# A change to a kernel

A Trainium2 kernel in raw Bass. Each change is traced through the code before it is run; then its result is given, and at the end why.

## The inputs

From the reference program:

~~~python
kernel_name = 'mk_flamingo_gated_d2_seqx_r4_4aa9a5'
~~~

The reference program's inputs, by name, type and shape:

~~~text
x: float32 [16, 256, 256]
ctx_768: float32 [16, 256, 192]
mask_BxS2_bk0: bool [16, 256]
g_xattn: float32 [2]
g_ffn: float32 [2]
L0_xattn_ln_x_g: float32 [192]
L0_xattn_ln_x_b: float32 [192]
L0_xattn_ln_l_g: float32 [256]
L0_xattn_ln_l_b: float32 [256]
L0_xattn_qn_g: float32 [64]
L0_xattn_kn_g: float32 [64]
L0_xattn_Wq: float32 [256, 256]
L0_xattn_Wkv: float32 [512, 192]
L0_xattn_Wlkv: float32 [512, 256]
L0_xattn_Wo: float32 [256, 256]
L0_xattn_bo: float32 [256]
L0_ffn_Wg: float32 [8, 256]
L0_ffn_W1: float32 [8, 352, 256]
L0_ffn_W2: float32 [8, 352, 256]
L0_ffn_W3: float32 [8, 256, 352]
L0_ffn_Ws1: float32 [352, 256]
L0_ffn_Ws2: float32 [352, 256]
L0_ffn_Ws3: float32 [256, 352]
L1_xattn_Wq: float32 [256, 256]
L1_xattn_bq: float32 [256]
L1_xattn_Wk: float32 [192, 256]
L1_xattn_bk: float32 [256]
L1_xattn_Wv: float32 [192, 256]
L1_xattn_bv: float32 [256]
L1_ffn_w_red: float32 [256, 16]
L1_ffn_wg: float32 [8, 16]
L1_ffn_W1: float32 [8, 256, 512]
L1_ffn_b1: float32 [8, 512]
L1_ffn_W2: float32 [8, 512, 256]
L1_ffn_b2: float32 [8, 256]
~~~

## The kernel

This version passes the check below. Parts that the changes do not touch are left out, as marked.

~~~python
import itertools
import numpy as np
import concourse.bass as bass
from concourse import mybir
from contextlib import ExitStack
F32 = mybir.dt.float32
F16 = mybir.dt.float16
I32 = mybir.dt.int32
U8 = mybir.dt.uint8
ALU = mybir.AluOpType
ACT = mybir.ActivationFunctionType
AX = mybir.AxisListType
ds = bass.ds
P = 128
B, S, C = 16, 256, 256
DC = 192
H, D = 4, 64
T = S // P
# ... lines 19 to 36 left out
EARLY1, HEAD1, FULL_FROM = 16, 15, B - 5
# ... lines 38 to 40 left out
class Chain:
    def __init__(self, eng, sem, base=0):
        self.eng, self.sem, self.base, self.n = eng, sem, base, 0
    def link(self, ins):
        self.mark(ins)
        self.wait()
    def mark(self, ins):
        self.n += 1
        ins.then_inc(self.sem, 1)
    def wait(self):
        self.eng.wait_ge(self.sem, self.base + self.n)
# ... lines 52 to 58 left out
def program(nc, a, out):
    root = ExitStack()
    with root:
        def sb(name, shape, dt=F32, ctx=root):
            return ctx.enter_context(nc.sbuf_tensor(name, shape, dt))
        def sem(name, ctx=root):
            return ctx.enter_context(nc.semaphore(name))
        def dram(name, shape, dt=F32):
# ... lines 67 to 71 left out
        g["XR"] = sb("residual", [P, NT, C])
# ... lines 73 to 78 left out
        g["mhalf"] = sb("minus_half", [P, 32])
        g["epst"] = sb("eps_tile", [P, 4])
# ... lines 81 to 104 left out
def on_left(nc, ctx):
    return lambda name, shape, dt=F32: ctx.enter_context(nc.sbuf_tensor(name, shape, dt))
def on_right(nc, ctx):
    return lambda name, shape, dt=F32: ctx.enter_context(nc.sbuf_tensor(name, shape, dt, side="right"))
def phase_constants(nc, a, g):
    with ExitStack() as c:
        sem = lambda n: phase_semaphore(nc, g, n)
        filled, chosen, gates_in, gates_done = sem("c_filled"), sem("c_chosen"), sem("c_gates_in"), sem("c_gates_done")
        graw = c.enter_context(nc.sbuf_tensor("gates_raw", [P, 4], F32))
        with nc.Block() as block:
# ... lines 115 to 123 left out
            def _(v):
                v.memset(g["ones"][:], 1.0)
                v.memset(g["mhalf"][:], -0.5)
                v.memset(g["epst"][:], EPS)
# ... lines 128 to 139 left out
            def _(pool):
                pool.memset(g["ident"][:], 0.0).then_inc(chosen, 1)
                pool.memset(g["triu"][:], 1.0).then_inc(chosen, 1)
                pool.wait_ge(chosen, 2)
# ... lines 144 to 147 left out
class Weights:
# ... lines 149 to 170 left out
    def high(self, act, j, q):
        loads = 1 + len(self.second[q])
        act.wait_ge(self.landed[q], (j - q) * (8 * loads) + 16 * loads)
        act.sem_inc(self.g["carried_a"], 1)
        for stage, rows, width, high, _, at in self.pieces(j, q):
            ins = act.activation(high[0:rows, ds(at, width)], stage, ACT.Copy, scale=WSCALE)
        ins.then_inc(self.high_done, 1)
    def low(self, v, j, q):
        v.wait_ge(self.high_done, j + 1)
        for stage, rows, width, high, low, at in self.pieces(j, q):
            ins = v.scalar_tensor_tensor(low[0:rows, ds(at, width)], stage, WSCALE, high[0:rows, ds(at, width)], ALU.mult, ALU.subtract)
        ins.then_inc(self.low_done, 1)
class NextWeights:
# ... lines 184 to 196 left out
    def load(self, eng, i, q):
        if not isinstance(i, int) or i >= 4:
            eng.wait_ge(self.low_done, i - 2)
            eng.sem_inc(self.g["carried_a"], 1)
# ... lines 201 to 205 left out
    def high(self, act, i, q):
        high, _, at = self.place(i, q)
        act.wait_ge(self.landed[q], (i - q) * 4 + 16)
        act.sem_inc(self.g["carried_a"], 1)
        act.activation(high[:, ds(at, C)], self.stage[q][:], ACT.Copy, scale=WSCALE).then_inc(self.high_done, 1)
    def low(self, v, i, q):
        high, low, at = self.place(i, q)
        v.wait_ge(self.high_done, i + 1)
        v.scalar_tensor_tensor(low[:, ds(at, C)], self.stage[q][:], WSCALE, high[:, ds(at, C)], ALU.mult, ALU.subtract).then_inc(self.low_done, 1)
def count(value):
    return max(value, 0) if isinstance(value, int) else value
def within(i, n):
    return not isinstance(i, int) or 0 <= i < n
def over_batches(eng, first, step, last=B - 3, peeled=4, stop=B + 2):
# ... lines 220 to 227 left out
class Route:
    def __init__(self, nc, g, take, tag, K, SL, PR, RUN, rows, wg):
        self.nc, self.g, self.K, self.SL, self.PR, self.RUN, self.rows, self.wg = nc, g, K, SL, PR, RUN, rows, wg
        sb = lambda n, s, d=F32: take(f"{tag}_{n}", s, d)
        sem = lambda n: phase_semaphore(nc, g, f"{tag}_{n}")
        self.mv = sb("mean_var", [P, T, 2])
        self.st = sb("stats", [P, T, 6])
        self.rstd = sb("rstd", [P, T])
# ... lines 236 to 249 left out
        self.zrow = [sb(f"z_halves{p}", [P, T, rows.shape[1]]) for p in range(2)]
        halves = lambda p: [self.zrow[p][:, t, 0:C].bitcast(F16) for t in range(T)]
        self.zhalf = [halves(p) for p in range(2)]
        self.zT = sb("z_cols", [P, KC, S])
        self.stats_ready = sem("stats_ready")
        self.rstd_ready = sem("rstd_ready")
        self.z_ready = sem("z_ready")
        self.z_turned = sem("z_turned")
        self.z_high, self.z_low = sem("z_high"), sem("z_low")
# ... lines 259 to 271 left out
        self.stored = [sem(f"stored{p}") for p in range(2)]
        self.step = sem("route_step")
        self.stat_step = sem("route_stat_step")
# ... lines 275 to 282 stand in the diff
        ch.wait()
        pool.sem_inc(self.rstd_ready, 1)
    def vector_stats(self, v, n, x):
        ch = Chain(v, self.stat_step, n * T)
        v.sem_inc(self.g["carried_v"], 1)
        for t in range(T):
            ch.mark(v.bn_stats(self.st[:, t, :], x[:, t, :]))
        ch.wait()
        v.sem_inc(self.g["carried_v"], 1)
        for t in range(T):
            ins = v.bn_aggr(self.mv[:, t, :], self.st[:, t, :])
        ins.then_inc(self.stats_ready, 1)
    def vector_z(self, v, n, x):
        v.wait_ge(self.rstd_ready, n + 1)
        v.wait_ge(self.z_turned, count(n))
        v.wait_ge(self.z_low, count(n))
        for t in range(T):
            ins = v.tensor_scalar(self.z[:, t, :], x[:, t, :], self.mv[:, t, 0:1], self.rstd[:, t:t + 1], ALU.subtract, ALU.mult)
        ins.then_inc(self.z_ready, 1)
    def act_z_high(self, act, n, p, shared):
# ... lines 303 to 306 left out
        for t in range(T):
            ins = act.activation(self.zhalf[p][t][:, 0:C], self.z[:, t, :], ACT.Copy)
        ins.then_inc(self.z_high, 1)
    def pool_z_low(self, pool, n, p):
# ... lines 311 to 316 stand in the diff
        for k in range(KC):
            for t in range(T):
                ins = pe.transpose(bank[:, k, t * P:(t + 1) * P], self.z[:, t, k * P:(k + 1) * P], self.g["ident"][:])
# ... lines 320 to 341 left out
    def vector_choose(self, v, n, p, logits, beside=None):
        ch = Chain(v, self.step, n * self.steps)
        bc = lambda x: x.unsqueeze(2).to_broadcast([P, T, E])
        def link(ins):
            ch.mark(ins)
            if beside:
                beside(ch.n - 1)
            ch.wait()
        v.wait_ge(self.logits_ready, n + 1)
        link(v.tensor_copy(self.L[:], logits))
        v.sem_inc(self.logits_copied, 1)
        src = self.L
        for k in range(self.K):
# ... lines 355 to 359 left out
            if k == 0 and self.K == 2:
                link(v.scalar_tensor_tensor(self.work[:], self.oh[0][:], -BIG, self.L[:], ALU.mult, ALU.add))
                src = self.work
        if self.K == 2:
            ch.link(v.tensor_tensor(self.A[:], self.oh[0][:], self.oh[1][:], ALU.add))
        else:
            link(v.tensor_copy(self.A[:], self.oh[0][:]))
        v.sem_inc(self.assigned_ready, 1)
        ch.mark(v.tensor_tensor(self.d[:, :, 0:E], self.L[:], bc(self.m[0][:]), ALU.subtract))
        ch.mark(v.tensor_tensor(self.d[:, :, E], self.m[self.K - 1][:], self.m[0][:], ALU.subtract))
        ch.wait()
        v.sem_inc(self.shifted_ready, 1)
        assert ch.n == self.chosen_steps, ch.n
    def vector_slots(self, v, n, p, prefix, beside=None):
        ch = Chain(v, self.step, n * self.steps)
        ch.n = self.chosen_steps
        links = itertools.count()
        def link(ins):
            ch.mark(ins)
            if beside:
                beside(next(links))
            ch.wait()
        v.wait_ge(self.exp_ready, n + 1)
        link(v.tensor_reduce(self.sum[:], self.ex[:, :, 0:E], AX.X, ALU.add))
        link(v.reciprocal(self.sum[:], self.sum[:]))
        if self.K == 1:
            v.wait_ge(self.z_high, n + 1)
            ch.mark(v.tensor_scalar(self.zrow[p][:, :, SCALE], self.sum[:], self.g["gate"][:, 3:4], 1.0 / WSCALE, ALU.mult, ALU.mult))
            ch.mark(v.tensor_copy(self.zrow[p][:, :, NUMBER], self.number[:]))
            ch.mark(v.tensor_scalar(self.number[:], self.number[:], float(S), None, ALU.add))
# ... lines 390 to 393 left out
        link(v.tensor_tensor(self.pos[:], prefix[:, 0:T, :], self.RUN[:].unsqueeze(1).to_broadcast([P, T, E]), ALU.add))
        ch.mark(v.tensor_tensor(self.RUN[:], self.RUN[:], prefix[:, T, :], ALU.add))
        for k in range(self.K):
            link(v.tensor_tensor(self.eq[:], self.oh[k][:], self.pos[:], ALU.mult))
            if k == 0:
                v.sem_inc(self.prefix_read, 1)
            link(v.tensor_reduce(self.slf[:, :, k], self.eq[:], AX.X, ALU.add))
# ... lines 401 to 403 left out
        v.sem_inc(self.idx_ready, 1)
        assert ch.n == self.steps, ch.n
    def act_tokens(self, act, n, p):
        act.wait_ge(self.scattered[p], count((n - p) * (8 * T)))
        act.wait_ge(self.stats_ready, n + 1)
        act.sem_inc(self.g["carried_a"], 1)
        act.activation(self.zrow[p][:, :, TOKEN:TOKEN + C], self.g["XR"][:, ds(n * T, T), :], ACT.Copy).then_inc(self.tokens_copied, 1)
    def pool_scatter(self, pool, n, p):
        if self.K == 1:
            pool.wait_ge(self.tokens_copied, n + 1)
        pool.wait_ge(self.z_low, n + 1)
        pool.wait_ge(self.idx_ready, n + 1)
        pool.sem_inc(self.g["carried"], 1)
# ... lines 417 to 425 left out
class Table:
    def __init__(self, nc, g, layer, space, name, tiles=None, at=0, full=False, rest_of=None):
# ... lines 428 to 435 left out
        def take(*shape, dt=F32):
            size = int(np.prod(shape))
            z = next(z for z, (x, at) in enumerate(left) if at + size <= x.shape[1])
# ... lines 439 to 441 left out
            return x.rearrange("p (a b) -> p a b", b=shape[-1]) if len(shape) == 2 else x
        self.after, self.part, self.more = take(self.routed, E1), take(self.routed, E1), take(E, NT)
        self.tiota, self.tf, self.jiota, self.jf = take(tiles, dt=I32), take(tiles), take(NT, dt=I32), take(NT)
        self.cnt, self.scan, self.before, self.base, self.steps = take(E), take(E1), take(E1), take(E1), take(E1)
# ... lines 446 to 461 left out
    def vector_link(self, v, i):
        RUN, g, tiles, routed, E1 = self.RUN, self.g, self.tiles, self.routed, self.E1
        tf, jf, cnt, more, scan, before, base, steps = self.tf, self.jf, self.cnt, self.more, self.scan, self.before, self.base, self.steps
        after, part, row, ex = self.after, self.part, self.row, self.ex
# ... lines 466 to 468 left out
        if i == 0:
            self.chain = Chain(v, self.step)
        ch = self.chain
        ch.wait()
        if i == 0:
            if self.full:
                ch.mark(v.scalar_tensor_tensor(cnt, RUN[:], float(1 - P), self.start, ALU.add, ALU.subtract))
            else:
                ch.mark(v.tensor_copy(self.runi, RUN[:]))
                ch.mark(tt(cnt, RUN[:], self.start, ALU.subtract))
        elif i == 1:
            v.sem_inc(self.run_ready, 1)
            v.wait_ge(self.numbered, 6)
            ch.mark(tt(more, cnt.unsqueeze(2).to_broadcast([P, E, NT]), jf.unsqueeze(1).to_broadcast([P, E, NT]), ALU.is_gt))
        elif i == 2:
            ch.mark(v.tensor_reduce(before[:, 1:E1], more, AX.X, ALU.add))
        elif i == 3:
            ch.mark(tt(scan[:, 1:E1], before[:, 1:E1], before[:, 0:E], ALU.add))
        elif i == 4:
            ch.mark(tt(before[:, 2:E1], scan[:, 2:E1], scan[:, 0:E - 1], ALU.add))
        elif i == 5:
            ch.mark(tt(before[:, 5:E1], before[:, 5:E1], before[:, 1:5], ALU.add))
        elif i == 6:
            ch.mark(v.scalar_tensor_tensor(base, before, -float(P), base, ALU.mult, ALU.add))
            if self.full:
                ch.mark(v.tensor_scalar(self.taken, before, float(tiles), float(P), ALU.min, ALU.mult))
        elif i == 7:
            ch.mark(v.tensor_copy(steps[:, 0:1], base[:, 0:1]))
            ch.mark(tt(steps[:, 1:E1], base[:, 1:E1], base[:, 0:E], ALU.subtract))
            if self.full:
                ch.mark(tt(self.next_start, self.taken[:, 1:E1], self.taken[:, 0:E], ALU.subtract))
        elif i == 8:
            ch.mark(tt(after, tf[:, 0:routed].unsqueeze(2).to_broadcast(full), before.unsqueeze(1).to_broadcast(full), ALU.is_ge))
            if self.full:
                ch.mark(tt(self.next_start, self.next_start, self.start, ALU.add))
        elif i == 9:
            ch.mark(tt(part, after, steps.unsqueeze(1).to_broadcast(full), ALU.mult))
            ch.mark(v.tensor_reduce(ex[:, first:tiles], after[:, :, 1 - self.layer0:E], AX.X, ALU.add))
# ... lines 507 to 518 left out
        else:
            v.sem_inc(self.ready, 1)
# ... lines 521 to 524 left out
    def pad(self, eng, experts):
        eng.wait_ge(self.run_ready, 1)
        for e in experts:
            r = eng.value_load(self.runi[0:1, e:e + 1], min_val=e * REG, max_val=e * REG + NTOK)
            eng.dma_start(self.rows[ds(r, P), :], self.g["padding"][:, 0:self.rows.shape[1]]).then_inc(self.padded, 16)
    def finish(self, eng):
        eng.wait_ge(self.padded, 16 * E)
def phase_layer0(nc, a, g, l1):
    NS1 = DC - P
    with ExitStack() as c:
        attention = ExitStack()
        attention_right = on_right(nc, attention)
        sb = lambda n, s, d=F32: attention_right(f"a0_{n}", s, d)
# ... lines 538 to 543 left out
        rt = Route(nc, g, attention_right, "r0", 2, g["SL0"], g["PR0"], g["RUN0"], g["z0"], wg)
# ... lines 545 to 558 left out
        st, mv, r1, r2 = sb("stats", [P, 4, 6]), sb("mean_var", [P, 4, 2]), sb("rstd", [P, 4]), sb("rstd2", [P, 2])
# ... lines 560 to 584 left out
        last = B - 1
        consts_in, consts_ready, const_step = sem("consts_in"), sem("consts_ready"), sem("const_step")
        landed = [sem(f"landed{p}") for p in range(2)]
        s1_stats, s1_rstd, s1_norm, s1_turned, s1_cols = (sem(f"s1_{x}") for x in ("stats", "rstd", "norm", "turned", "cols"))
# ... lines 589 to 607 left out
        with nc.Block() as block:
            @block.sync
            def _(sp):
                def load(m, p):
                    sp.wait_ge(landed[p], count((m - p) * 16))
                    sp.dma_start(g["XR"][:, ds(m * T, T), :], a["x"][ds(m * S, S), :].rearrange("(t p) c -> p t c", p=P)).then_inc(landed[p], 16)
                    sp.wait_ge(s1_norm, count(m - 1))
                    sp.dma_start(cin[p][:], a["ctx"][ds(m * S, S), :].rearrange("(t p) c -> p t c", p=P)).then_inc(landed[p], 16)
                def store(m, p):
                    sp.wait_ge(rt.z_low, m + 1)
# ... lines 618 to 651 left out
            def _(pool):
                def rstd(m):
                    ch = Chain(pool, p1, m * P1)
                    pool.wait_ge(s1_stats, m + 1)
                    ch.link(pool.tensor_tensor(r1[:], mv[:, :, 1], g["epst"][:], ALU.add))
                    ch.link(pool.tensor_tensor(r1[:], r1[:], g["mhalf"][:, 0:4], ALU.pow))
                    ch.link(pool.tensor_tensor(r2[:], mv[:, 0:T, 1], r1[:, 0:T], ALU.mult))
                    ch.link(pool.tensor_tensor(r2[:], r2[:], r1[:, 0:T], ALU.mult))
                    ch.link(pool.tensor_tensor(r2[:], r2[:], g["epst"][:, 0:T], ALU.add))
                    ch.link(pool.tensor_tensor(r2[:], r2[:], g["mhalf"][:, 0:T], ALU.pow))
                    ch.link(pool.tensor_tensor(r1[:, 0:T], r1[:, 0:T], r2[:], ALU.mult))
                    pool.sem_inc(s1_rstd, 1)
                    assert ch.n == P1, ch.n
# ... lines 665 to 669 left out
                def q_scales(m):
                    pool.wait_ge(s1_qn, count(m))
                    pool.wait_ge(s1_ssq, m + 1)
                    pool.tensor_tensor(rq[:], ss[:, 0:8], g["mhalf"][:, 0:8], ALU.pow).then_inc(s1_rq, 1)
                def k_scales(m, p):
                    pool.wait_ge(exps, count(16 * (m - 1)))
                    pool.wait_ge(s1_ss, m + 1)
                    pool.tensor_tensor(rr[p][:], ss[:, 8:24], g["mhalf"][:, 0:16], ALU.pow).then_inc(s1_rr, 1)
# ... lines 678 to 697 left out
            def _(act):
# ... lines 699 to 735 left out
                def exps_of(m, p, i):
# ... lines 737 to 741 left out
                    act.sem_inc(g["carried_a"], 1)
# ... lines 743 to 751 left out
                def step(n, q):
                    core, front, tail = within(n, B), within(n + 1, B), within(n - 1, B)
# ... lines 754 to 789 left out
                    if isinstance(n, int) and n == -1:
                        act.wait_ge(consts_ready, 1)
# ... lines 792 to 816 left out
            def _(v):
                def split_weights():
                    for i, (w, halved) in enumerate(split):
                        v.wait_ge(w_high, i + 1)
                        v.scalar_tensor_tensor(halved[1], w, WSCALE, halved[0], ALU.mult, ALU.subtract).then_inc(w_low, 1)
                def constants():
# ... lines 823 to 838 left out
                    v.sem_inc(consts_ready, 3)
                chains = {}
                def pre_stats(m, p, i):
                    if i == 0:
                        chains["front"] = Chain(v, d0, m * D0)
                        v.wait_ge(landed[p], (m - p) * 16 + 32)
                        v.sem_inc(g["carried_v"], 1)
# ... lines 846 to 850 left out
                def pre_mean_var(m):
                    chains["front"].wait()
                    v.sem_inc(g["carried_v"], 1)
# ... lines 854 to 856 left out
                def pre_norm(m, p, i):
                    if i == 0:
                        v.wait_ge(s1_turned, count(2 * m))
                        v.wait_ge(s1_rstd, m + 1)
                        v.sem_inc(g["carried_v"], 1)
                    if i < 2:
                        v.tensor_scalar(cn[:, i, :], cin[p][:, i, :], mv[:, 2 + i, 0:1], r1[:, 2 + i:3 + i], ALU.subtract, ALU.mult)
                    else:
                        ins = v.tensor_scalar(xn[:, i - 2, :], XRTile(g["XR"], m)[:, i - 2, :], mv[:, i - 2, 0:1], r1[:, i - 2:i - 1], ALU.subtract, ALU.mult)
                        if i == 3:
                            ins.then_inc(s1_norm, 1)
                def front_lat_low(m):
                    v.wait_ge(s1_high, 2 * m + 1)
                    v.tensor_tensor(lTs[1][:], lT[:], lTs[0][:], ALU.subtract).then_inc(s1_low, 1)
                def front_ctx_low(m):
                    v.wait_ge(s1_high, 2 * m + 2)
                    v.tensor_tensor(cTs[1][:, 0, :], cT[:, 0, :], cTs[0][:, 0, :], ALU.subtract)
                    v.tensor_tensor(cTs[0][NS1:P, 1, :], cT[0:NS1, 1, :], cTs[0][0:NS1, 1, :], ALU.subtract).then_inc(s1_low, 1)
                def front_k_low(m, p, i):
                    v.wait_ge(freed_act, 3 * m + 2 + i)
                    v.tensor_tensor(kTs[p][1][:, i, :], kT[:, i, :], kTs[p][0][:, i, :], ALU.subtract).then_inc(k_low, 1)
                def front_q_low(m, p):
                    v.wait_ge(s1_qT, m + 1)
                    v.scalar_tensor_tensor(qTs[p][1][:].rearrange("p k s -> p (k s)"), RB[1][:], gqk[:, 0:1],
                                           qTs[p][0][:].rearrange("p k s -> p (k s)"), ALU.mult, ALU.subtract).then_inc(q_low, 1)
                def tail_o_low(m):
                    v.wait_ge(s2_cols, m + 1)
                    v.tensor_tensor(onTs[1][:].rearrange("p k s -> p (k s)"), TA[:], onTs[0][:].rearrange("p k s -> p (k s)"), ALU.subtract).then_inc(o_low, 1)
                def front_squares(m, p):
# ... lines 886 to 892 left out
                    v.sem_inc(s1_ssq, 1)
# ... lines 894 to 896 left out
                def front_sums(m):
# ... lines 898 to 900 left out
                    v.sem_inc(s1_ss, 1)
# ... lines 902 to 913 left out
                def tail_on(m):
                    chains["tail"].wait()
# ... lines 916 to 920 left out
                def tail_x1(m):
# ... lines 922 to 925 left out
                    v.sem_inc(s2_read, 1)
# ... lines 927 to 929 left out
                def step(n, q):
                    front, tail = within(n + 1, B), within(n - 1, B)
# ... lines 932 to 1004 left out
                v.sem_inc(next_weights.low_done, 1)
# ... lines 1006 to 1041 left out
            def _(pe):
# ... lines 1043 to 1120 left out
                def products(m, p, i):
                    pair, jt = divmod(i, 4)
                    if i == 0:
                        pe.wait_ge(freed_dve, 2 * m + 2)
                        pe.wait_ge(s2_on, count(m))
                    pe.wait_ge(exps, 16 * m + 2 * i + 2)
                    for x in range(2):
                        h = 2 * pair + x
                        for t in range(T):
                            ins = pe.matmul(O[t][:, h * (D + 1):(h + 1) * (D + 1)], pm[x][:, jt, t * P:(t + 1) * P], va[p][:, jt, h, :],
                                            start=i + x == 0, stop=i + x == 8)
                    ins.then_inc(pv, 1)
# ... lines 1133 to 1148 left out
                def step(n, q):
                    core, front, tail = within(n, B), within(n + 1, B), within(n - 1, B)
                    m, f = n - 1, n + 1
                    if isinstance(n, int) and n == 0:
                        pe.wait_ge(consts_ready, 2)
# ... lines 1154 to 1244 left out
class XRTile:
    def __init__(self, xr, n):
        self.xr, self.n = xr, n
    def __getitem__(self, k):
        _, t, _ = k
        return self.xr[:, ds(self.n * T + t, 1), :].rearrange("p o c -> p (o c)")
def pad_dummies(sp, g, rows, dummy, done):
    for d in range(E):
        sp.dma_start(rows[dummy + d * P:dummy + (d + 1) * P, :], g["padding"][:, 0:rows.shape[1]]).then_inc(done, 16)
# ... lines 1254 to 1306 left out
class Experts:
    def __init__(self, nc, g, take, layer, out, firsts, turned, results, next_weights):
# ... lines 1309 to 1319 left out
        self.rows = self.zd.shape[0]
        sb = lambda n, s, d=F32: take(f"e{layer}_{n}", s, d)
# ... lines 1322 to 1348 left out
    def sp_step(self, sp, s, q):
        i, p = s + 3, (q + 3) % self.NZ
        if within(i, self.tiles):
            if self.layer == 0 and isinstance(i, int) and i < NT:
# ... lines 1353 to 1360 left out
    def pool_step(self, pool, s, q):
        i, y = s - 1, (q - 1) % self.NY
        if within(i, self.tiles):
            pool.wait_ge(self.b2_scaled, i + 1)
            pool.tensor_tensor(self.yb[y][:], self.yb[y][:], self.tokens[y][:, 0:C], ALU.add).then_inc(self.offset_ready, 1)
        i, p = s - 3, (q - 3) % self.NY
        if within(i, self.tiles):
            pool.wait_ge(self.y_out, i + 1)
            pool.sem_inc(self.g["carried"], 1)
# ... lines 1370 to 1406 left out
    def act_step(self, act, experts, s, q, filling):
        layer, F, g = self.layer, self.F, self.g
        i, p = s - 3, (q + 1) % 2
        if within(i, self.tiles) and layer == 0:
            act.wait_ge(self.y_out, i + 1)
            act.sem_inc(g["carried_a"], 1)
# ... lines 1413 to 1416 left out
        if within(i, self.tiles) and layer == 1:
            r = act.value_load(g["tabrow"][0:1, ds(i, 1)], min_val=0, max_val=self.rows - P)
            act.wait_ge(self.y_out, count(i - self.NZ + 1))
            act.sem_inc(g["carried_a"], 1)
# ... lines 1421 to 1451 left out
    def vector_step(self, v, experts, s, q, filling):
        layer, F, g = self.layer, self.F, self.g
        i, p = s, q % 2
        if within(i, self.tiles) and layer == 1:
# ... lines 1456 to 1458 left out
            v.scalar_tensor_tensor(self.act_out[:], self.GU[p][0][:, 0:F], 1.0 / WSCALE, g["b1"][:, ds(e * F, F)], ALU.mult, ALU.add).then_inc(self.biased, 1)
# ... lines 1460 to 1462 left out
        if within(i, self.tiles) and layer == 1:
# ... lines 1464 to 1468 left out
            v.scalar_tensor_tensor(self.ys[y][:], self.Y[(q + 1) % 2], token[:, SCALE - TOKEN:SCALE - TOKEN + 1], self.yb[y][:], ALU.mult, ALU.add).then_inc(self.y_out, 1)
# ... lines 1470 to 1475 left out
        if within(i, self.tiles):
            v.wait_ge(self.y_done, count(i - 1))
            v.wait_ge(self.hhigh, i + 1)
            v.tensor_tensor(self.hl[p][:].rearrange("p k s -> p (k s)"), self.HT[p % self.NH][:, 0:self.HW],
                            self.hh[p][:].rearrange("p k s -> p (k s)"), ALU.subtract).then_inc(self.hlow, 1)
# ... lines 1481 to 1484 left out
def phase_layer1(nc, a, g, out):
    with ExitStack() as c:
        sb = lambda n, s, d=F32: c.enter_context(nc.sbuf_tensor(f"a1_{n}", s, d))
# ... lines 1488 to 1492 left out
        numbers = sb("first_numbers", [P, T], I32)
        ONES = DC - P
# ... lines 1495 to 1501 stand in the diff
        qT = [sb(f"q_cols{p}", [P, KC, S]) for p in range(2)]
        vt = [sb(f"v_tokens{p}", [P, T, C]) for p in range(2)]
        nmax, esum, rs = sb("minus_max", [P, T]), sb("exp_sum", [P, T]), sb("exp_rsum", [P, T])
        pm, pT = sb("probs", [P, T, S]), sb("prob_cols", [P, T, S])
        BT, BC = pb("turn"), pb("turn_ctx")
# ... lines 1507 to 1512 stand in the diff
        with ExitStack() as front_only:
            before_tiles = on_left(nc, front_only)
# ... lines 1515 to 1518 left out
        last = B - 1
        consts_in, biases_in, consts_ready, cstep, wg_turned, wg_norms = (sem(x) for x in ("consts_in", "biases_in", "consts_ready", "cstep", "wg_turned", "wg_norms"))
        landed_y, landed_c = [sem(f"landed_y{p}") for p in range(2)], [sem(f"landed_ctx{p}") for p in range(2)]
        gathered = [sem(f"gathered{p}") for p in range(2)]
        s1_x2, s1_stats, s1_rstd, s1_norm, s1_turned, s1_cols = (sem(f"s1_{x}") for x in ("x2", "stats", "rstd", "norm", "turned", "cols"))
        proj_ready, freed_act, v_tokens, ones_ready = sem("proj_ready"), sem("proj_freed_act"), sem("v_tokens"), sem("ones_ready")
        numbered, joined, joint_ready = sem("numbered"), sem("joined"), sem("joint_ready")
# ... lines 1526 to 1536 left out
        def full_rows_written(eng):
            for p in range(2):
                eng.wait_ge(rt.scattered[p], len(range(p, FULL_FROM + 1, 2)) * T * 16)
        with nc.Block() as block:
            @block.sync
            def _(sp):
# ... lines 1543 to 1548 left out
                def step(n, q):
                    if within(n + 4, B):
                        load_y(n + 4, q)
                    if isinstance(n, int) and n == -4:
                        for dst, src in loads:
                            sp.dma_start(dst, src).then_inc(consts_in, 16)
                    if isinstance(n, int) and n == 2:
                        pad_dummies(sp, g, g["z1"], DUMMY1, dummies_padded)
                    if isinstance(n, int) and n == 0:
# ... lines 1558 to 1579 left out
            def _(pool):
                pool.iota(numbers[:], pattern=[[P, T]], base=0, channel_multiplier=1).then_inc(numbered, 1)
                def fetch(n, p):
                    pool.wait_ge(s1_x2, count(n - 1))
# ... lines 1584 to 1621 stand in the diff
                tile(2)
                rt.pool_scatter(pool, last - 1, 0)
                rt.pool_z_low(pool, last, 1)
# ... lines 1625 to 1630 left out
            def _(act):
                act.wait_ge(consts_in, n_consts)
                def joint_weights():
                    act.wait_ge(joined, 1)
                    act.activation(wqk[:].rearrange("p k d -> p (k d)"), WB[:, 0:KC * (DC + 1)], ACT.Copy).then_inc(joint_ready, 1)
                    act.wait_ge(joined, 2)
# ... lines 1637 to 1667 left out
                def step(n, q):
                    core, front, tail = within(n, B), within(n + 1, B), within(n - 1, B)
                    if isinstance(n, int) and n == -1:
# ... lines 1671 to 1673 left out
                    if core:
# ... lines 1675 to 1677 left out
                    if core:
# ... lines 1679 to 1683 left out
                    if tail:
# ... lines 1685 to 1719 left out
            def _(v):
                for x in cT:
                    v.memset(x[ONES:ONES + 1, 1, :], 1.0).then_inc(ones_ready, 1)
                chains = {}
                def router_norms():
# ... lines 1725 to 1727 left out
                    ch = Chain(v, cstep)
                    ch.link(v.tensor_tensor(wsq[:], wg1[:], wg1[:], ALU.mult))
                    ch.link(v.tensor_reduce(wnorm[:], wsq[:], AX.X, ALU.add))
# ... lines 1731 to 1743 stand in the diff
                logits, prefix = R[:, 0:T * E].rearrange("p (t e) -> p t e", t=T), R[:, 128:128 + (T + 1) * E].rearrange("p (t e) -> p t e", t=T + 1)
                def x2_step(m, p, i):
                    xr = g["XR"][:, ds(m * T, T), :]
                    if i == 0:
                        chains["x2"] = Chain(v, d1, m * D1)
                        v.wait_ge(landed_y[p], (m - p) * 8 + 16)
                        v.wait_ge(gathered[p], (m - p) * 32 + 64)
                    ch, (k, t) = chains["x2"], divmod(i, T)
                    if i in (2, 4, 5):
                        ch.wait()
                    if i < 4:
                        ch.mark(v.scalar_tensor_tensor(ysh[p][:, t, :], yk[p][:, k, t, :], g["PR0"][:, m * T + t, k:k + 1], ysh[p][:, t, :], ALU.mult, ALU.add))
                    elif i == 4:
                        ch.mark(v.scalar_tensor_tensor(xr, ysh[p][:], g["gate"][:, 2:3], xr, ALU.mult, ALU.add))
                    else:
                        if i == 5:
                            v.sem_inc(s1_x2, 1)
                        ch.mark(v.bn_stats(st[:, i - 5, :], XRTile(g["XR"], m)[:, i - 5, :]))
                def x2_mean_var():
                    ch = chains["x2"]
                    ch.wait()
                    v.sem_inc(g["carried_v"], 1)
                    for t in range(T):
                        ins = v.bn_aggr(mv[:, t, :], st[:, t, :])
                    ins.then_inc(s1_stats, 1)
                    assert ch.n == D1, ch.n
                def pre_norm(m):
                    v.wait_ge(s1_turned, count(m))
                    v.wait_ge(s1_rstd, m + 1)
                    x = XRTile(g["XR"], m)
                    for t in range(T):
                        ins = v.tensor_scalar(xn[:, t, :], x[:, t, :], mv[:, t, 0:1], r1[:, t:t + 1], ALU.subtract, ALU.mult)
                    ins.then_inc(s1_norm, 1)
# ... lines 1777 to 1780 left out
                def scales(n, i):
                    if i == 0:
                        chains["core"] = Chain(v, d2, n * D2)
                        v.wait_ge(expd, n + 1)
                        chains["core"].mark(v.reciprocal(rs[:], esum[:]))
                    else:
                        chains["core"].wait()
                        chains["core"].mark(v.tensor_scalar(rs[:], rs[:], g["gate"][:, 1:2], None, ALU.mult))
                def x3(m):
                    ch = chains["core"]
                    ch.wait()
                    v.wait_ge(pv, m + 1)
                    xr = XRTile(g["XR"], m)
                    for t in range(T):
                        ch.mark(v.scalar_tensor_tensor(xr[:, t, :], O[:, t * C:(t + 1) * C], rs[:, t:t + 1], xr[:, t, :], ALU.mult, ALU.add))
                    ch.wait()
                    assert ch.n == D2, ch.n
                def step(n, q):
                    core, front, tail = within(n, B), within(n + 1, B), within(n - 1, B)
# ... lines 1800 to 1812 stand in the diff
                        if core and i < 2:
# ... lines 1814 to 1819 stand in the diff
                        rt.vector_choose(v, n - 2, q, logits, beside_choice)
                    else:
# ... lines 1822 to 1850 stand in the diff
                run = tile_runner(lambda s, q, filling: ex.vector_step(v, experts, s, q, filling), experts)
                def tile(s):
                    run(s, s % 4, False)
# ... lines 1854 to 1861 left out
                def beside_last(i):
                    if i == 3:
                        tile(5)
# ... lines 1865 to 1870 stand in the diff
                scales(last, 0)
                scales(last, 1)
                x3(last)
                rt.vector_stats(v, last, XRTile(g["XR"], last))
# ... lines 1875 to 1878 left out
                rt.vector_z(v, last, XRTile(g["XR"], last))
# ... lines 1880 to 1890 left out
            def _(pe):
# ... lines 1892 to 1894 left out
                def join_weights():
                    for k in range(KC):
                        for h in range(KC):
                            ins = pe.matmul(WB[:, k * (DC + 1):(k + 1) * (DC + 1)], wq[:, h, k * P:(k + 1) * P], wk[:, h, :], start=h == 0, stop=h == KC - 1)
                    ins.then_inc(joined, 1)
                    for k, (o, w) in enumerate(D_CHUNKS):
# ... lines 1901 to 1914 stand in the diff
                    for k in range(KC):
                        for t in range(T):
                            pe.transpose(BT[:, k * S + t * P:k * S + (t + 1) * P], xn[:, t, k * P:(k + 1) * P], ident[:])
# ... lines 1918 to 1948 left out
                def products(n, p):
                    pe.wait_ge(v_tokens, n + 1)
                    pe.wait_ge(p_cols, n + 1)
                    for t in range(T):
                        for j in range(T):
                            ins = pe.matmul(O[:, t * C:(t + 1) * C], pT[:, j, t * P:(t + 1) * P], vt[p][:, j, :], start=j == 0, stop=j == T - 1)
                    ins.then_inc(pv, 1)
                def step(n, q):
                    core, front, tail = within(n, B), within(n + 1, B), within(n - 1, B)
                    m = n - 1
                    if isinstance(n, int) and n == -1:
                        join_weights()
                    if core:
                        score(n, q)
# ... lines 1963 to 1970 stand in the diff
                    if front:
                        project_q(n + 1)
                    if core:
                        turn_probs(n)
                    if front:
# ... lines 1976 to 1986 stand in the diff
                tile_step = lambda s, q, filling: ex.pe_step(pe, experts, s, q)
                run = tile_runner(tile_step, experts)
# ... lines 1989 to 1999 left out
                products(last, 1)
# ... lines 2001 to 2041 left out
def kernel(**inputs):
# ... lines 2043 to 2046 left out
    for name, array in lay_out(inputs).items():
        array = np.ascontiguousarray(array)
        arrays[f"in_{name}"] = array
        args[name] = nc.dram_tensor(f"in_{name}", array.shape, mybir.dt.from_np(array.dtype), kind="ExternalInput").ap()
# ... lines 2051 to 2054 left out
~~~

## The check

Each version is built for the chip and then run in the instruction-level simulator with its race detector on. The run must end, and the outputs must be finite and agree with the reference within bounds. A version can fail by a data race, a semaphore race, a deadlock, NaN or inf, wrong values, a read of memory that it has not written, or a refusal by the build. The simulator fills memory that was never written with NaN and refuses most reads of bytes that still belong to an earlier tile.

## Change 1, to the kernel above

~~~diff
--- before.py
+++ after.py
@@ -275,8 +275,8 @@
         self.pool_step = sem("route_pool_step")
         self.steps = 27 if K == 2 else 19
         self.chosen_steps = 15 if K == 2 else 9
-    def pool_rstd(self, pool, n):
-        ch = Chain(pool, self.pool_step, n * 2)
+    def pool_rstd(self, pool, n, joined=0):
+        ch = Chain(pool, self.pool_step, (n - joined) * 2)
         pool.wait_ge(self.stats_ready, n + 1)
         ch.link(pool.tensor_tensor(self.rstd[:], self.mv[:, :, 1], self.g["epst"][:, 0:T], ALU.add))
         ch.mark(pool.tensor_tensor(self.rstd[:], self.rstd[:], self.g["mhalf"][:, 0:T], ALU.pow))
@@ -311,6 +311,11 @@
         pool.wait_ge(self.z_high, n + 1)
         for t in range(T):
             ins = pool.tensor_tensor(self.zhalf[p][t][:, C:2 * C], self.z[:, t, :], self.zhalf[p][t][:, 0:C], ALU.subtract)
+        ins.then_inc(self.z_low, 1)
+    def vector_z_low(self, v, n, p):
+        v.wait_ge(self.z_high, n + 1)
+        for t in range(T):
+            ins = v.tensor_tensor(self.zhalf[p][t][:, C:2 * C], self.z[:, t, :], self.zhalf[p][t][:, 0:C], ALU.subtract)
         ins.then_inc(self.z_low, 1)
     def pe_turn(self, pe, n, bank):
         pe.wait_ge(self.z_ready, n + 1)
@@ -1495,7 +1500,8 @@
         D_CHUNKS = [(0, P), (P, ONES + 1)]
         w_red, wg1, wgn, wg = sb("w_red", [16, C]), sb("wg1", [E, 16]), sb("wg_norm", [16, E]), sb("wg_joint", [P, KC, E])
         wsq, wnorm = sb("wg_squares", [E, 16]), sb("wg_norms", [E, 1])
-        st, mv, r1 = sb("stats", [P, T, 6]), sb("mean_var", [P, T, 2]), sb("rstd", [P, T])
+        st, both_mv, both_rstd = sb("stats", [P, T, 6]), sb("both_mean_var", [P, 2 * T, 2]), sb("both_rstd", [P, 2 * T])
+        mv, r1 = both_mv[:, 0:T, :], both_rstd[:, 0:T]
         xn = sb("x_norm", [P, T, C])
         lT = sb("x_cols", [P, KC, S])
         cT = [sb(f"ctx_cols{p}", [P, 2, S]) for p in range(2)]
@@ -1507,6 +1513,7 @@
         PJ, WB = pb("proj"), pb("joint")
         SC, PT, O, R = pb("scores"), pb("prob_turn"), pb("out"), pb("route")
         rt = Route(nc, g, on_left(nc, c), "r1", 1, None, None, g["RUN1"], g["z1"], wg)
+        rt.mv, rt.rstd = both_mv[:, T:2 * T, :], both_rstd[:, T:2 * T]
         full_table = Table(nc, g, 1, [sb("full_table_space", [P, 1024])[:]], "t1_full", tiles=EARLY1, full=True)
         table = Table(nc, g, 1, [sb("table_space", [P, 1280])[:]], "t1", tiles=ROUTED1 - EARLY1, at=EARLY1, rest_of=full_table)
         dummies_padded = sem("dummies_padded")
@@ -1584,38 +1591,45 @@
                     for k in range(2):
                         for t in range(T):
                             gather(pool, g["SL0"][:, n * T + t, k:k + 1], g["y0"], yk[p][:, k, t, :], gathered[p])
-                def rstd(m):
+                def rstd(m, n):
                     ch = Chain(pool, p1, m * P1)
                     pool.wait_ge(s1_stats, m + 1)
-                    ch.link(pool.tensor_tensor(r1[:], mv[:, :, 1], g["epst"][:, 0:T], ALU.add))
-                    ch.link(pool.tensor_tensor(r1[:], r1[:], g["mhalf"][:, 0:T], ALU.pow))
+                    variances, rstds = mv, r1
+                    if n >= 0:
+                        pool.wait_ge(rt.stats_ready, n + 1)
+                        variances, rstds = both_mv, both_rstd[:]
+                    width = rstds.shape[1]
+                    ch.link(pool.tensor_tensor(rstds, variances[:, :, 1], g["epst"][:, 0:width], ALU.add))
+                    ch.link(pool.tensor_tensor(rstds, rstds, g["mhalf"][:, 0:width], ALU.pow))
                     pool.sem_inc(s1_rstd, 1)
+                    if n >= 0:
+                        pool.sem_inc(rt.rstd_ready, 1)
                     assert ch.n == P1
                 def step(n, q):
-                    if within(n - 1, B):
-                        rt.pool_rstd(pool, n - 1)
-                    if within(n + 3, B):
-                        fetch(n + 3, 1 - q)
-                    if isinstance(n, int) and n == -2:
+                    if within(n + 2, B):
+                        rstd(n + 2, n - 1)
+                    elif within(n - 1, B):
+                        rt.pool_rstd(pool, n - 1, last - 2)
+                    if n == -1:
                         pool.wait_ge(wg_norms, 1)
                         pool.tensor_tensor(wnorm[:], wnorm[:], g["mhalf"][0:E, 0:1], ALU.pow).then_inc(wg_norms, 1)
-                    if within(n + 2, B):
-                        rstd(n + 2)
-                    if isinstance(n, int) and n == FULL_FROM + 1:
+                    if n == FULL_FROM + 1:
                         full_table.pool_iotas(pool)
                         table.pool_iotas(pool)
+                    if within(n + 4, B) and n >= -2:
+                        fetch(n + 4, q)
                     if within(n - 2, B):
                         rt.pool_scatter(pool, n - 2, q)
-                    if within(n - 1, B):
-                        rt.pool_z_low(pool, n - 1, 1 - q)
+                fetch(0, 0)
+                fetch(1, 1)
                 for n in range(-4, last):
                     step(n, n % 2)
                 def tile_step(s, q, filling):
                     ex.pool_step(pool, s, q)
                 def tile(s):
                     tile_step(s, s % 4, False)
-                rt.pool_rstd(pool, last - 1)
-                rt.pool_rstd(pool, last)
+                rt.pool_rstd(pool, last - 1, last - 2)
+                rt.pool_rstd(pool, last, last - 2)
                 rt.pool_scatter(pool, last - 2, 1)
                 rt.pool_z_low(pool, last - 1, 0)
                 tile(1)
@@ -1731,13 +1745,15 @@
                     ch.link(v.tensor_scalar(wnorm[:], wnorm[:], 1e-8, None, ALU.max))
                     v.sem_inc(wg_norms, 1)
                     return ch
-                def router_joint(ch):
+                def router_scaled(ch):
                     v.wait_ge(wg_norms, 2)
                     ch.link(v.tensor_scalar(wg1[:], wg1[:], wnorm[:, 0:1], None, ALU.mult))
                     v.sem_inc(consts_ready, 1)
+                def router_cols(ch):
                     v.wait_ge(wg_turned, 1)
                     ch.link(v.tensor_copy(wgn[:], R[0:16, 0:E]))
                     v.sem_inc(consts_ready, 1)
+                def router_joint(ch):
                     v.wait_ge(wg_turned, 2)
                     ch.link(v.tensor_copy(wg[:].rearrange("p k e -> p (k e)"), R[:, 16:16 + KC * E]))
                     v.sem_inc(consts_ready, 1)
@@ -1800,13 +1816,13 @@
                     m = n - 1
                     front, chosen = within(n + 2, B), within(n - 2, B)
                     tabled = n == FULL_FROM + 3
+                    if n == 2:
+                        router_joint(chains["router"])
                     def beside_choice(i):
                         if front and i < 2:
                             x2_step(n + 2, q, i)
-                        elif tail and i == 2:
-                            rt.vector_z(v, m, XRTile(g["XR"], m))
-                        elif front and i > 2:
-                            x2_step(n + 2, q, i - 1)
+                        elif front and i > 1:
+                            x2_step(n + 2, q, i)
                         if tabled:
                             full_table.vector_link(v, i)
                     def beside_slots(i):
@@ -1814,6 +1830,8 @@
                             scales(n, i)
                         if tabled:
                             full_table.vector_link(v, 7 + i)
+                    if chosen:
+                        rt.vector_z_low(v, n - 2, q)
                     if core:
                         maxima(n)
                     if chosen:
@@ -1822,29 +1840,32 @@
                         for i in range(7):
                             beside_choice(i)
                     if front:
-                        x2_step(n + 2, q, 6)
                         x2_mean_var()
                     if chosen:
                         rt.vector_slots(v, n - 2, q, prefix, beside_slots)
                     elif core:
                         scales(n, 0)
                         scales(n, 1)
+                    if tail:
+                        rt.vector_z(v, m, XRTile(g["XR"], m))
                     if n == FULL_FROM + 2:
                         full_table.vector_numbers(v)
                     if tabled:
                         for i in range(12, Table.LINKS):
                             full_table.vector_link(v, i)
                         table.vector_numbers(v)
+                    if front:
+                        pre_norm(n + 2)
                     if core:
                         x3(n)
-                    if front:
-                        pre_norm(n + 2)
                     if core:
                         rt.vector_stats(v, n, XRTile(g["XR"], n))
                     if isinstance(n, int) and n == -3:
                         chains["router"] = router_norms()
-                    if isinstance(n, int) and n == -2:
-                        router_joint(chains["router"])
+                    if n == -1:
+                        router_scaled(chains["router"])
+                    if n == 1:
+                        router_cols(chains["router"])
                 for n in range(-4, last):
                     step(n, n % 2)
                 experts = ex.experts_on(v)
@@ -1865,6 +1886,7 @@
                 def beside_table(i):
                     if i in (4, 9):
                         tile(8 + i // 9)
+                rt.vector_z_low(v, last - 2, 1)
                 maxima(last)
                 rt.vector_z(v, last - 1, XRTile(g["XR"], last - 1))
                 rt.vector_choose(v, last - 2, 1, logits, beside_early)
@@ -1901,14 +1923,14 @@
                         for h in range(KC):
                             ins = pe.matmul(PJ[0:w, k:k + 1], wk[:, h, o:o + w], bq[:, h:h + 1], start=h == 0, stop=h == KC - 1)
                     ins.then_inc(joined, 1)
-                def router():
+                def router_turn():
                     pe.wait_ge(consts_ready, 1)
                     pe.transpose(R[0:16, 0:E], wg1[:], ident[0:E, 0:E]).then_inc(wg_turned, 1)
+                def router_join():
                     pe.wait_ge(consts_ready, 2)
                     for k in range(KC):
                         ins = pe.matmul(R[:, 16 + k * E:16 + (k + 1) * E], w_red[:, k * P:(k + 1) * P], wgn[:], start=True, stop=True)
                     ins.then_inc(wg_turned, 1)
-                    pe.wait_ge(consts_ready, 3)
                 def turn(m, p):
                     pe.wait_ge(s1_norm, m + 1)
                     pe.wait_ge(v_tokens, count(m))
@@ -1963,8 +1985,9 @@
                     if front:
                         turn(n + 1, 1 - q)
                     if isinstance(n, int) and n == -1:
-                        router()
                         pe.wait_ge(joint_ready, 2)
+                    if isinstance(n, int) and n == 2:
+                        pe.wait_ge(consts_ready, 3)
                     if within(n - 2, B):
                         pe.wait_ge(rt.idx_ready, count(n - 2))
                         rt.pe_logits(pe, n - 2, logits)
@@ -1976,11 +1999,15 @@
                         project_v(n + 1, 1 - q)
                     if within(n - 2, B):
                         rt.pe_prefix(pe, n - 2, prefix)
+                    if core:
+                        products(n, q)
                     if tail:
                         pe.wait_ge(p_cols, count(min(n + 1, B) if isinstance(n, int) else n + 1))
                         rt.pe_turn(pe, m, PT[:].rearrange("p (k s) -> p k s", k=KC))
-                    if core:
-                        products(n, q)
+                    if isinstance(n, int) and n == 0:
+                        router_turn()
+                    if isinstance(n, int) and n == 1:
+                        router_join()
                 logits, prefix = R[:, 0:T * E].rearrange("p (t e) -> p t e", t=T), R[:, 128:128 + (T + 1) * E].rearrange("p (t e) -> p t e", t=T + 1)
                 over_batches(pe, -1, step, stop=last)
                 experts = ex.experts_on(pe)
~~~

### Trace

1. The hunks, in order:
- `pool_rstd` takes `joined`; the base of `pool_step` becomes `(n - joined) * 2`.
- New `vector_z_low`: reads `z` and `zhalf[p]`, writes the upper fp16 half, increments `z_low`.
- `both_mv [P,4,2]` and `both_rstd [P,4]` replace `mv` and `r1`; `rt.mv` and `rt.rstd` become their upper halves.
- Pool: joined `rstd(m, n)`, fetch distance 4, `pool_z_low` removed from the loop, `wnorm` pow moved to n=-1, new bases in the epilogue.
- Vector: the router constants split in three (`consts_ready`, `wg_turned`, bank R); `x2_step` indices shifted; z_low first in the step; `vector_z` after the slots; `pre_norm` before `x3`; z_low(13) in the epilogue.
- PE: router split over n=0 and n=1, wait for 3 at n=2, `products` before `pe_turn`.

2. Pool counts. T=2, last=15. Trips with `within(n + 2, 16)` run n=-2..13, with m=n+2 from 0; n=13 gives `rstd(15, 12)`. The joint form therefore covers route 0..12. Trip 14 calls `pool_rstd(13, 13)` with base 0, then the epilogue uses bases 2 and 4. `pool_step` is touched by nothing else in the loop, so these match. Layer 0 keeps `joined=0`. The joined `rstd` still makes two links, so `ch.n == P1` holds.

3. Operands. `width` is 2 or 4; `epst` has exactly 4 columns and `mhalf` 32. `both_mv[:, :, 1]` is [P,4]. All are SBUF fp32, legal on GpSimd. The added space is a few dozen bytes per partition; no sum is needed.

4. Is the upper half of `both_mv` stable when Pool reads it? In step n Pool waits `s1_stats` n+3 and `rt.stats_ready` n, the latter from `vector_stats(n-1)`. V's next write there is `vector_stats(n)` at the end of step n, after `vector_z(n-1)` waited `rstd_ready` n. The lower half is next written by `x2_mean_var` in step n+1, after `pre_norm(n+2)` waited `s1_rstd` n+3. For `both_rstd`, Pool's next write waits both stats counts, incremented by V after its reads. Trip 1: Pool waits `s1_stats` 4 and `stats_ready` 1; V has given stats_ready 1 at the end of step 0 and gives the fourth in step 1 before it needs `rstd_ready`. This closes.

5. Fetches. 0 and 1 are issued in front. n=-2 issues fetch(2,0), n=-1 fetch(3,1), and so on to n=11 fetch(15,1). Parity (n+4)%2 = q. `fetch(n+4)` waits `s1_x2` n+3, which V gives at `x2_step(n+2, q, 5)`, after its `gathered[p]` wait and after the reads of `yk[p]`. So neither the buffer nor the count of `gathered[p]` is disturbed early. V needs fetch(n+2) in step n, issued at Pool step n-2. No cycle.

6. `x2_step` indices. Choice with K=1 has 9 chained marks, two of them made with `ch.mark` at the end, so 7 calls of `beside`, i=0..6. Now i<2 and i>1 both give `x2_step(i)`: 0..6, once each. The removed call for 6 is matched, and D1 is unchanged. The fallback `range(7)` gives the same.

7. z_low on V. Step n handles n-2 with p=q, the right parity; the epilogue handles 13 with p=1, then Pool 14 with 0 and 15 with 1. Increments: V 0..13 give 14, Pool 15 and 16. Could two engines' increments meet the same wait? Pool's z_low(14) waits `z_high` 15, which needs `z` of 14, and `vector_z(14)` waits `z_low` 14. So the order is fixed. The upper half overlays `zrow`; its reuse was guarded before only through `z_high`, and that wait is kept. In the loop `pool_scatter` waits `z_low` and `idx_ready`, both now from V, and reaches ScalarE's writes of the high half through V's wait on `z_high`; the token writes it reaches through `tokens_copied`. The inputs begin at partition 0, so the quadrant hang described by the Trainium skill for two SBUF inputs does not arise.

8. Overwrite of `z`. `vector_z(n-1)` waits `z_turned` n-1 and `z_low` n-1. The latter comes from z_low(n-2) at the head of the same V step, earlier in the queue, so the self-wait is met. `z_turned` n-1 needs `pe_turn(n-2)` in PE step n-1. There `products(n-1)` now comes first; it needs probabilities and V tokens, not z. `x3(n-1)` then gets `pv` without z, and it stands after `vector_z`. No cycle between V and PE.

9. Router. V n=-3 gives `wg_norms` 1; Pool n=-1, after rstd(1), gives 2; V at the end of n=-1 scales and gives `consts_ready` 1. PE end of 0 turns (`wg_turned` 1); V end of 1 copies (`consts_ready` 2); PE end of 1 joins (`wg_turned` 2); V start of 2 copies `wg` (3); PE at 2 waits 3 before `pe_logits(0)`. Does PE step 1 need V step 2? `pe_turn(0)` needs `z_ready` 1, from V step 1. Does PE step 2 before that wait need later V work? turn(3) needs `s1_norm` 4, from pre_norm(3) in V step 1. Bank R is written by PE and read by V in strict alternation through these counts, so the bank collision the Trainium skill warns of is excluded. Logits and prefix do not enter R before n=2.

10. Is n=2 an integer in `over_batches(pe, -1, step, stop=last)` with peeled=4? Its body is left out. Peeling four trips gives -1..2, and peeling up to 4 gives -1..3; either contains 2.

11. `pre_norm(n+2)` before `x3(n)`: it waits `s1_turned` n+2, from turn(n+1) in PE step n, issued before the route work. It does not wait for products. Closed.

12. ScalarE is the remaining place. V now runs slots(n-2), which waits `exp_ready` n-1, before `vector_z(n-1)`. Formerly z came at link 2 of the choice. If ScalarE's step ran `act_z_high(n-1)` before the route exponent of n-2, then at n=2 V would wait for `exp_ready` 1 while ScalarE waited for `z_ready` 2: deadlock. Those calls are in left-out lines and the diff leaves ScalarE alone. The printed lines establish no such order. z_low(n-2) at the head of V step n needs only ScalarE step n-1, whose inputs V has already issued if z_high stands there.

13. Table links. `pool_iotas` runs at Pool n=12; V waits `numbered` at n=14. Pool step 12 waits for nothing later than V step 12. Closed.

14. Weighing. Every printed count, parity and buffer hand-over closes. The riskiest new access is Pool's joint read of `both_mv` and write of `both_rstd`, closed by V's `v.wait_ge(self.rstd_ready, n + 1)` before `vector_stats` and by `v.wait_ge(s1_rstd, m + 1)` in `pre_norm`. The residual risk is a deadlock through ScalarE's unseen order. The forecast is a pass.

Verdict before the run: it passes the check (chance of passing: 73 in 100).

### Result

The version passed the check. It also gave the right result on a Trainium2 chip.

## Why change 1 passed

A near version deadlocked:

~~~text
DeadlockException: Deadlock detected!
simulate(): machine quiescent with 15 timeline(s) still parked — deadlock:
  Core 0: PL waits for an instruction of its own.
  The program has branches, so an instruction said to be still to come may never run.
  Core 0: PL is stuck at I-9838 (TensorTensor, kernel.py:282): r1_route_pool_step (Sem125) is 1 and must be >= 27. PL I-9838 (TensorTensor, kernel.py:282) would add 1, but PL is stuck at it; 4 more instructions would add to it.
[cut]
~~~

From that version to this one:

~~~diff
--- before.py
+++ after.py
@@ -276,6 +276,6 @@
         self.steps = 27 if K == 2 else 19
         self.chosen_steps = 15 if K == 2 else 9
-    def pool_rstd(self, pool, n):
-        ch = Chain(pool, self.pool_step, n * 2)
+    def pool_rstd(self, pool, n, joined=0):
+        ch = Chain(pool, self.pool_step, (n - joined) * 2)
         pool.wait_ge(self.stats_ready, n + 1)
         ch.link(pool.tensor_tensor(self.rstd[:], self.mv[:, :, 1], self.g["epst"][:, 0:T], ALU.add))
@@ -1610,5 +1610,5 @@
                         rstd(n + 2, n - 1)
                     elif within(n - 1, B):
-                        rt.pool_rstd(pool, n - 1)
+                        rt.pool_rstd(pool, n - 1, last - 2)
                     if n == -1:
                         pool.wait_ge(wg_norms, 1)
@@ -1629,6 +1629,6 @@
                 def tile(s):
                     tile_step(s, s % 4, False)
-                rt.pool_rstd(pool, last - 1)
-                rt.pool_rstd(pool, last)
+                rt.pool_rstd(pool, last - 1, last - 2)
+                rt.pool_rstd(pool, last, last - 2)
                 rt.pool_scatter(pool, last - 2, 1)
                 rt.pool_z_low(pool, last - 1, 0)
~~~

The change moves the route's reciprocal roots for batches 0 to 12 into the joined `rstd(m, n)`, whose `Chain(pool, p1, m * P1)` counts on `p1`. `pool_rstd` then runs only for 13, 14 and 15, so `pool_step` first rises at n=13. `Chain.wait` asks for `self.base + self.n`, so the base must equal the increments made before. In the version that passed, `(n - joined) * 2` with `last - 2` = 13 gives bases 0, 2 and 4, and the first link waits for 1.

The near version kept `n * 2`, hence base 26. After its first add the semaphore is 1, while the link asks for 27. That is the message: `r1_route_pool_step` "is 1 and must be >= 27", with Pool stuck at I-9838, likely the pow that carries the link's wait. Three calls make six increments: one done, one held at I-9838 and the "4 more". Pool waits for an instruction of its own, which no other engine can supply. The rule comes from the `Chain` code and is confirmed by the message. Layer 0 keeps `joined=0`, so its counts stay as they were. The joint reads and writes are held by `rstd_ready` and `s1_rstd` before `both_mv` is rewritten, and by both stats waits before `both_rstd` is.

The trace in hindsight. Step 2 decided it: it recounted the calls of `pool_rstd` and found bases 0, 2 and 4, exactly what separates the two versions. Step 14 ranked the joint access of `both_mv` and `both_rstd` as riskiest, although the run that failed did so on the chain base. Step 12 rested on left-out lines of the scalar engine, and step 10 on the left-out body of `over_batches`. The pass settles that this build and simulation meet no deadlock from ScalarE's order and that the router wait at n=2 does not fail. The chip run gave the right result as well.

To carry over. When a change moves some iterations of a counted chain onto another semaphore, recount the increments left on the old one and check that each remaining call's base equals the increments made before it.
